# A change to a kernel

A Trainium2 kernel in raw Bass for eight cores. Each change is traced through the code before it is run; then its result is given, and at the end why.

## The inputs

From the reference program:

~~~python
kernel_name = 'mk_conv_preact_d2_conv_nhwc256_b5a441'
_drawn_inputs = setup_inputs
def setup_inputs(seed: int = 0):
    np.random.seed(seed)
    _w = jnp.asarray
    def _rec_inputs():
        import jax
        import jax.numpy as jnp
        _gk = jax.random.key(seed)
        x = -8.268e-05 + 0.9999 * jax.random.normal(jax.random.fold_in(_gk, 1), (16, 112, 112, 256), jnp.float32)
        return x
    x = _rec_inputs()
    def _L0_conv_setup():
        import jax, jax.numpy as jnp
        import numpy as np
        @jax.custom_vjp
        def ste_sign(x):
            return jnp.where(x >= 0, jnp.ones((), x.dtype), -jnp.ones((), x.dtype))
        def _ste_fwd(x):
            return (ste_sign(x), x)
        def _ste_bwd(x, g):
            return (g * (jnp.abs(x) <= 1).astype(g.dtype),)
        ste_sign.defvjp(_ste_fwd, _ste_bwd)
        key = jax.random.key(seed)
        k1, k2 = jax.random.split(key)
        x = jax.random.normal(k1, (16, 112, 112, 256), dtype=jnp.float32)
        kernel = jax.random.normal(k2, (3, 3, 256, 1), dtype=jnp.float32) * 0.1
        return {'x': x, 'kernel': kernel}
    _L0_conv_all = _L0_conv_setup()
    _L0_conv_in = {k: v for k, v in _L0_conv_all.items() if k in ('kernel', )}
    del _L0_conv_all
    def _L1_conv_setup():
        import jax, jax.numpy as jnp
        import numpy as np
        @jax.custom_vjp
        def ste_sign(x):
            return jnp.where(x >= 0, jnp.ones((), x.dtype), -jnp.ones((), x.dtype))
        def _ste_fwd(x):
            return (ste_sign(x), x)
        def _ste_bwd(x, g):
            return (g * (jnp.abs(x) <= 1).astype(g.dtype),)
        ste_sign.defvjp(_ste_fwd, _ste_bwd)
        key = jax.random.key(seed)
        k1, k2 = jax.random.split(key)
        x = jax.random.normal(k1, (16, 112, 112, 256), dtype=jnp.float32)
        kernel = jax.random.normal(k2, (3, 3, 256, 1), dtype=jnp.float32) * 0.1
        return {'x': x, 'kernel': kernel}
    _L1_conv_all = _L1_conv_setup()
    _L1_conv_in = {k: v for k, v in _L1_conv_all.items() if k in ('kernel', )}
    del _L1_conv_all
    return {
        "x": x,
        "L0_conv_kernel": _L0_conv_in["kernel"],
        "L1_conv_kernel": _L1_conv_in["kernel"],
    }
def setup_inputs(seed=0):
    import zlib
    import numpy as np
    out = dict(_drawn_inputs(seed))
    spreads = {}
    factors = {}
    for name, (base, spread) in spreads.items():
        noise = np.random.default_rng([zlib.crc32(name.encode()), seed]).standard_normal(out[name].shape)
        drawn = base * np.exp(spread * noise) if base else spread * noise
        out[name] = jnp.asarray(drawn.astype(out[name].dtype))
    for name, factor in factors.items():
        out[name] = (out[name] * factor).astype(out[name].dtype)
    return out
~~~

## The kernel

This version passes the check below.

~~~python
from contextlib import ExitStack
import numpy as np
import concourse.bass as bass
from concourse import mybir
from concourse.bass_utils import run_bass_kernel_spmd
ALU = mybir.AluOpType
ACT = mybir.ActivationFunctionType
F32 = mybir.dt.float32
BF16 = mybir.dt.bfloat16
FP8 = mybir.dt.float8e4
U32 = mybir.dt.uint32
NCORES = 8
N, H, W, C = 16, 112, 112, 256
GROUP = 8
CC = C // NCORES
GROUPS = CC // GROUP
ITEMS = GROUPS * N
BLOCK = 4
BLOCKS = ITEMS // BLOCK
LAYERS = 2
TAPS = 3
M = 128
PITCH = H + 1
GROUP_BANDS = GROUP * TAPS * PITCH
FIRST_BANDS = GROUP_BANDS + M - PITCH
BANDS = GROUPS * GROUP_BANDS
BAND_W = BANDS + M - PITCH
ROW_W = M + BANDS + M
BAND_ROW = TAPS * PITCH
COPIES = 28
BUFFERS = 7
SLOTS = 4
SLOT_PITCH = 128
MEAN1_AT = W
MEANS0_AT = W + 1
PAIR = 2
AHEAD = 3
HALF = GROUP // 2
SINGLE_BLOCKS = 3
SINGLE = SINGLE_BLOCKS * BLOCK
BETWEEN = 6
EARLY_BLOCKS = 4
LEAD = 6
GAIN_FROM = 3
BY_SCALAR = (1, 3)
COMPARE_LEAD = 3
WARM_UP = (45, 12, 22)
RING = 2
SUMS = 16
PAIRS = SUMS // PAIR
STORE_ITEMS = 2
HALVED = 2
CONSTANTS = 2 + 2 * LAYERS
DMA = 16
def sign_conv_kernel(nc, x, k, out):
    band_rows = nc.dram_tensor("band_rows", [LAYERS * COPIES, ROW_W], FP8, kind="Internal").ap()
    with ExitStack() as ctx:
        def sb(name, shape, dt):
            return ctx.enter_context(nc.sbuf_tensor(name, shape, dt))
        def sem(name):
            return ctx.enter_context(nc.semaphore(name))
        blocks = sb("blocks", [H, BUFFERS, BLOCK, GROUP, W], F32)
        bands = [sb(f"bands{layer}", [H + layer, BAND_W], FP8) for layer in range(LAYERS)]
        signs = [sb(f"signs{layer}", [H + layer, RING, GROUP, W + 2], BF16) for layer in range(LAYERS)]
        unread = [sb(f"unread{layer}", [H, RING, GROUP, W], BF16) for layer in range(LAYERS)]
        pair_sums = sb("pair_sums", [H, PAIRS, 1 + PAIR], F32)
        other_totals = sb("other_totals", [H, SUMS], F32)
        means0 = sb("means0", [H, 2, PAIR], F32)
        conv_sums = sb("conv_sums", [H, SUMS], F32)
        compared = sb("compared", [H, GROUP, W], BF16)
        averager = sb("averager", [H, H], F32)
        idle = sb("idle", [H, M], BF16)
        taps = sb("taps", [CC, LAYERS, TAPS, TAPS], F32)
        tap_rows = sb("tap_rows", [CC, LAYERS * BAND_ROW + 2], FP8)
        zeros = sb("zeros", [LAYERS * COPIES, M], FP8)
        tap_sums = sb("tap_sums", [CC, 3, TAPS], F32)
        sum_rows = sb("sum_rows", [CC, TAPS, PITCH], FP8)
        slots = ctx.enter_context(nc.psum_tensor("slots", [M, SLOTS, GROUP, SLOT_PITCH], F32))
        taps_loaded = sem("taps_loaded")
        idle_set = sem("idle_set")
        zeros_set = sem("zeros_set")
        taps_signed = sem("taps_signed")
        taps_placed = sem("taps_placed")
        tap_sums_ready = sem("tap_sums_ready")
        sum_rows_ready = sem("sum_rows_ready")
        first_rows_stored = [sem(f"first_rows_stored{layer}") for layer in range(LAYERS)]
        other_rows_stored = [sem(f"other_rows_stored{layer}") for layer in range(LAYERS)]
        first_bands = [sem(f"first_bands{layer}") for layer in range(LAYERS)]
        other_bands = [sem(f"other_bands{layer}") for layer in range(LAYERS)]
        constants_set = sem("constants_set")
        first_loaded = [sem(f"first_loaded{i}") for i in range(SINGLE)]
        loaded = [sem(f"loaded{b}") for b in range(BUFFERS)]
        stored = [sem(f"stored{b}") for b in range(BUFFERS)]
        image_sum_ready = sem("image_sum_ready")
        conv_sum_ready = sem("conv_sum_ready")
        own_mean0_ready = sem("own_mean0_ready")
        means_ready = sem("means_ready")
        means0_taken = sem("means0_taken")
        sign_ready = [sem("sign0_ready"), sem("sign1_ready")]
        conv_ready = [sem("conv0_ready"), sem("conv1_ready")]
        added = sem("added")
        totals_ready = sem("totals_ready")
        compared_ready = sem("compared_ready")
        def item(i):
            b, j = divmod(i, BLOCK)
            return blocks[:, b % BUFFERS, j, :, :]
        def slot(i):
            return slots[0:H, i % SLOTS, :, 0:W]
        def carried(i):
            return (i + AHEAD) // PAIR if (i + AHEAD) % PAIR == 0 and i + AHEAD < ITEMS else None
        def taken(i):
            return i // PAIR - SLOTS // PAIR + 1
        def mean1_of(i):
            return slots[0:H, i % SLOTS, 0, MEAN1_AT:MEAN1_AT + 1]
        def carried_means0(i):
            return slots[0:H, i % SLOTS, 0, MEANS0_AT:MEANS0_AT + PAIR]
        def mean1_and_carried(i):
            return slots[0:H, i % SLOTS, 0, MEAN1_AT:MEANS0_AT + PAIR]
        def own_mean0(i):
            return slots[0:H, i % SLOTS, 0, MEANS0_AT:MEANS0_AT + 1]
        def mean0_of(i):
            return means0[:, i // PAIR % 2, i % PAIR:i % PAIR + 1]
        def by_scalar(i):
            return SINGLE <= i < ITEMS and i % BLOCK in BY_SCALAR
        def image_sum(i):
            return pair_sums[:, i // PAIR % PAIRS, 1 + i % PAIR:2 + i % PAIR]
        def conv_sum(i):
            return conv_sums[:, i % SUMS:i % SUMS + 1]
        def total_of(i):
            if carried(i) is not None:
                return pair_sums[:, carried(i) % PAIRS, 0:1]
            return other_totals[:, i % SUMS:i % SUMS + 1]
        def total_and_carried(i):
            return pair_sums[:, carried(i) % PAIRS, :]
        def sign_of(layer, i):
            return signs[layer][0:H, i % RING, :, 1:W + 1]
        def valid(i):
            return 0 <= i < ITEMS
        def store_items(b):
            return STORE_ITEMS if b + 1 < BLOCKS else 1
        def parts(i):
            return [slice(0, GROUP)] if i < ITEMS - HALVED else [slice(0, HALF), slice(HALF, GROUP)]
        def parts_before(i):
            return i + max(0, i - (ITEMS - HALVED))
        block = ctx.enter_context(nc.Block())
        @block.sync
        def _(sp):
            def load(b):
                if b >= BUFFERS:
                    sp.wait_ge(stored[b % BUFFERS], b // BUFFERS * (BLOCK // STORE_ITEMS) * DMA)
                sp.dma_start(blocks[:, b % BUFFERS, :, :, :], x[b]).then_inc(loaded[b % BUFFERS], DMA)
            def load_first(i):
                sp.dma_start(item(i), x[i // BLOCK, :, i % BLOCK, :, :]).then_inc(first_loaded[i], DMA)
            def store(i, items, channels):
                b, j = divmod(i, BLOCK)
                sp.dma_start(out[b, :, j:j + items, channels, :], blocks[:, b % BUFFERS, j:j + items, channels, :]
                             ).then_inc(stored[b % BUFFERS], DMA)
            def store_rows(layer, c0, c1, signal):
                sp.dma_start(
                    band_rows[layer * COPIES:(layer + 1) * COPIES, M + c0 * BAND_ROW:M + c1 * BAND_ROW].rearrange(
                        "r (c t) -> c r t", c=c1 - c0),
                    tap_rows[c0:c1, layer * BAND_ROW:(layer + 1) * BAND_ROW].unsqueeze(1).broadcast_to(
                        [c1 - c0, COPIES, BAND_ROW])).then_inc(signal, DMA)
            def load_bands(layer, first, end, signal):
                for h in range(0, H, COPIES):
                    start = layer * COPIES * ROW_W + M + 1 - h + first
                    src = bass.AP(band_rows.tensor, start, [[ROW_W - 1, COPIES], [1, end - first]])
                    sp.dma_start(bands[layer][h:h + COPIES, first:end], src).then_inc(signal, DMA)
            sp.dma_start(taps[:, :, :, :], k).then_inc(taps_loaded, DMA)
            load_first(0)
            load_first(1)
            sp.wait_ge(zeros_set, 2)
            for end in (0, ROW_W - M):
                sp.dma_start(band_rows[:, end:end + M], zeros[:, :]).then_inc(first_rows_stored[0], DMA)
            for layer in range(LAYERS):
                sp.wait_ge(taps_placed, (layer + 1) * TAPS)
                store_rows(layer, 0, GROUP + 1, first_rows_stored[layer])
            load_first(2)
            load_first(3)
            sp.wait_ge(first_rows_stored[0], 3 * DMA)
            load_bands(0, 0, FIRST_BANDS, first_bands[0])
            for i in range(SLOTS, BETWEEN):
                load_first(i)
            sp.wait_ge(first_rows_stored[1], DMA)
            load_bands(1, 0, FIRST_BANDS, first_bands[1])
            sp.wait_ge(sum_rows_ready, 3)
            sp.dma_start(bands[1][H:H + 1, 0:BANDS].rearrange("p (c t) -> p c t", c=CC),
                         sum_rows[:, :, :].rearrange("c d t -> c (d t)")).then_inc(first_bands[1], DMA)
            for i in range(BETWEEN, SINGLE):
                load_first(i)
            for b in range(SINGLE_BLOCKS, EARLY_BLOCKS):
                load(b)
            sp.dma_start(bands[1][H:H + 1, BANDS:], zeros[0:1, 0:BAND_W - BANDS]).then_inc(other_bands[1], DMA)
            for layer in range(LAYERS):
                store_rows(layer, GROUP + 1, CC, other_rows_stored[layer])
            load(EARLY_BLOCKS)
            for layer in range(LAYERS):
                sp.wait_ge(other_rows_stored[layer], DMA)
                load_bands(layer, FIRST_BANDS, BAND_W, other_bands[layer])
            for b in range(EARLY_BLOCKS + 1, BUFFERS):
                load(b)
            for b in range(BLOCKS):
                count = store_items(b)
                for i in range(b * BLOCK, (b + 1) * BLOCK, count):
                    for part, channels in enumerate(parts(i)):
                        sp.wait_ge(added, parts_before(i) + count + part)
                        store(i, count, channels)
                if b >= 1 and b - 1 + BUFFERS < BLOCKS:
                    load(b - 1 + BUFFERS)
            for b in range(BUFFERS):
                sp.wait_ge(stored[b], sum(len(parts(i)) for c in range(b, BLOCKS, BUFFERS)
                                          for i in range(c * BLOCK, (c + 1) * BLOCK, store_items(c))) * DMA)
        @block.gpsimd
        def _(pool):
            nc.gpsimd.memset(signs[1][96:H + 1, :, :, :], 1.0).then_inc(constants_set, 1)
            fills = [(signs[layer][0:H, :, :, edge:edge + 1], beside)
                     for layer, beside in enumerate((0.0, 0.5)) for edge in (0, W + 1)]
            fills += [(averager[:, :], 1.0 / (H * W * GROUP))]
            for count, (where, value) in enumerate(fills):
                pool.wait_ge(constants_set, count + 1)
                nc.gpsimd.memset(where, value).then_inc(constants_set, 1)
            for i in range(ITEMS):
                pool.wait_ge(conv_sum_ready, i + 1)
                if i >= SUMS:
                    pool.wait_ge(means_ready, i - SUMS + 1)
                nc.gpsimd.tensor_tensor(total_of(i), image_sum(i), conv_sum(i), ALU.subtract).then_inc(totals_ready, 1)
        @block.scalar
        def _(act):
            def sum_image(i):
                b, j = divmod(i, BLOCK)
                if i < SINGLE:
                    act.wait_ge(first_loaded[i], DMA)
                elif j == 0:
                    whole = sum(c % BUFFERS == b % BUFFERS for c in range(SINGLE_BLOCKS, b + 1))
                    act.wait_ge(loaded[b % BUFFERS], whole * DMA)
                if i >= SUMS:
                    act.wait_ge(means_ready, i - SUMS + 1)
                if i >= RING:
                    act.wait_ge(image_sum_ready, i - RING + 1)
                nc.scalar.activation(unread[0][:, i % RING, :, :], item(i), ACT.Copy,
                                     accum_out=image_sum(i)).then_inc(image_sum_ready, 1)
            def sum_conv(i):
                act.wait_ge(conv_ready[0], i + 1)
                if i >= SUMS:
                    act.wait_ge(means_ready, i - SUMS + 1)
                if i >= RING:
                    act.wait_ge(conv_sum_ready, i - RING + 1)
                nc.scalar.activation(unread[1][:, i % RING, :, :], slot(i), ACT.Copy,
                                     accum_out=conv_sum(i)).then_inc(conv_sum_ready, 1)
            def take_means(i):
                act.wait_ge(means_ready, i + 1)
                nc.scalar.copy(means0[:, carried(i) % 2, :], carried_means0(i)).then_inc(means0_taken, 1)
            def compare(i):
                act.wait_ge(means0_taken, taken(i))
                if any(map(by_scalar, range(i))):
                    act.wait_ge(sign_ready[0], max(filter(by_scalar, range(i))) + 1)
                nc.scalar.activation(compared[:, :, :], item(i), ACT.Sign, bias=mean0_of(i), scale=-1.0
                                     ).then_inc(compared_ready, 1)
            summed = SLOTS
            for i in range(summed):
                sum_image(i)
            for i in range(ITEMS):
                if i >= 1 and carried(i - 1) is not None:
                    take_means(i - 1)
                sum_conv(i)
                end = min(summed + (1 if i < GAIN_FROM else 2), i + 1 + LEAD, ITEMS)
                for j in range(summed, end):
                    sum_image(j)
                summed = end
                if by_scalar(i + COMPARE_LEAD):
                    compare(i + COMPARE_LEAD)
        @block.vector
        def _(dve):
            nc.vector.memset(idle[:, :].bitcast(U32), 0).then_inc(idle_set, 1)
            nc.vector.memset(tap_rows[:, :].bitcast(U32), 0).then_inc(zeros_set, 1)
            nc.vector.memset(zeros[:, :].bitcast(U32), 0).then_inc(zeros_set, 1)
            dve.wait_ge(taps_loaded, DMA)
            nc.vector.tensor_scalar(taps[:, :, :, :], taps[:, :, :, :], 0.0, 0.5,
                                    ALU.is_ge, ALU.subtract).then_inc(taps_signed, 1)
            dve.wait_ge(taps_signed, 1)
            dve.wait_ge(zeros_set, 2)
            for layer in range(LAYERS):
                row = tap_rows[:, layer * BAND_ROW:(layer + 1) * BAND_ROW].rearrange("c (d t) -> c d t", d=TAPS)
                for dy in range(TAPS):
                    nc.vector.tensor_scalar(row[:, :, TAPS - 1 - dy], taps[:, layer, dy, :],
                                            -4.0, None, ALU.mult, saturate=False).then_inc(taps_placed, 1)
            upper, lower, whole = (tap_sums[:, s, :] for s in range(3))
            nc.vector.tensor_tensor(upper, taps[:, 1, 0, :], taps[:, 1, 1, :], ALU.add).then_inc(tap_sums_ready, 1)
            nc.vector.tensor_tensor(lower, taps[:, 1, 1, :], taps[:, 1, 2, :], ALU.add).then_inc(tap_sums_ready, 1)
            dve.wait_ge(tap_sums_ready, 2)
            nc.vector.tensor_tensor(whole, upper, taps[:, 1, 2, :], ALU.add).then_inc(tap_sums_ready, 1)
            dve.wait_ge(tap_sums_ready, 3)
            nc.vector.tensor_scalar(sum_rows[:, :, :], whole.unsqueeze(2).broadcast_to([CC, TAPS, PITCH]),
                                    2.0, None, ALU.mult, saturate=False).then_inc(sum_rows_ready, 1)
            dve.wait_ge(sum_rows_ready, 1)
            nc.vector.tensor_scalar(sum_rows[:, :, 0], lower, 2.0, None, ALU.mult,
                                    saturate=False).then_inc(sum_rows_ready, 1)
            nc.vector.tensor_scalar(sum_rows[:, :, H - 1], upper, 2.0, None, ALU.mult,
                                    saturate=False).then_inc(sum_rows_ready, 1)
            dve.wait_ge(constants_set, CONSTANTS)
            def sign0(i):
                if i < SLOTS:
                    dve.wait_ge(own_mean0_ready, i + 1)
                else:
                    dve.wait_ge(means0_taken, taken(i))
                if i >= RING:
                    dve.wait_ge(conv_ready[0], i - RING + 1)
                if by_scalar(i):
                    dve.wait_ge(compared_ready, sum(map(by_scalar, range(i + 1))))
                    nc.vector.tensor_scalar(sign_of(0, i), compared[:, :, :], 0.0, 0.5,
                                            ALU.is_le, ALU.subtract).then_inc(sign_ready[0], 1)
                else:
                    mean = own_mean0(i) if i < SLOTS else mean0_of(i)
                    nc.vector.tensor_scalar(sign_of(0, i), item(i), mean, 0.5,
                                            ALU.is_ge, ALU.subtract).then_inc(sign_ready[0], 1)
            def bit1(i):
                dve.wait_ge(means_ready, i + 1)
                if i >= RING:
                    dve.wait_ge(conv_ready[1], i - RING + 1)
                nc.vector.scalar_tensor_tensor(sign_of(1, i), slot(i), mean1_of(i), item(i),
                                               ALU.add, ALU.is_le).then_inc(sign_ready[1], 1)
            def add(i):
                for part, channels in enumerate(parts(i)):
                    dve.wait_ge(conv_ready[1], parts_before(i) + 1 + part)
                    nc.vector.tensor_tensor(item(i)[:, channels, :], item(i)[:, channels, :], slot(i)[:, channels, :],
                                            ALU.subtract).then_inc(added, 1)
            for t in range(-1, ITEMS + 3):
                if valid(t + 1):
                    sign0(t + 1)
                if valid(t - 2):
                    bit1(t - 2)
                if valid(t - 3):
                    add(t - 3)
        @block.tensor
        def _(pe):
            def warm_up(count):
                for _ in range(count):
                    nc.tensor.matmul(slots[:, SLOTS - 1, 0, :], idle[:, :], idle[:, :], start=True, stop=True,
                                     skip_group_check=True)
            def bring_own_mean0(i):
                pe.wait_ge(image_sum_ready, i + 1)
                nc.tensor.matmul(own_mean0(i), averager[:, :], image_sum(i),
                                 start=True, stop=True, skip_group_check=True).then_inc(own_mean0_ready, 1)
            def means(i):
                pe.wait_ge(totals_ready, i + 1)
                if carried(i) is None:
                    where, what = mean1_of(i), total_of(i)
                else:
                    pe.wait_ge(image_sum_ready, (carried(i) + 1) * PAIR)
                    where, what = mean1_and_carried(i), total_and_carried(i)
                nc.tensor.matmul(where, averager[:, :], what,
                                 start=False, stop=True, skip_group_check=True).then_inc(means_ready, 1)
            def take_slot(i):
                if i >= SLOTS:
                    pe.wait_ge(added, i - SLOTS + 1)
            def conv(layer, i):
                g = i // N
                if i == 0:
                    pe.wait_ge(first_bands[layer], (H // COPIES + layer) * DMA)
                elif i == N:
                    pe.wait_ge(other_bands[layer], (H // COPIES + layer) * DMA)
                pe.wait_ge(sign_ready[layer], i + 1)
                for c in range(GROUP):
                    for dx in range(TAPS):
                        at = ((g * GROUP + c) * TAPS + dx) * PITCH
                        last = nc.tensor.matmul(
                            slots[:, i % SLOTS, c, 0:W], bands[layer][:, at:at + M],
                            signs[layer][:, i % RING, c, dx:dx + W],
                            start=(layer == 0 and c % HALF == 0 and dx == 0), stop=(layer == 1 and dx == TAPS - 1),
                            skip_group_check=True)
                    if layer == 1 and any(c + 1 == channels.stop for channels in parts(i)):
                        last.then_inc(conv_ready[1], 1)
                if layer == 0:
                    last.then_inc(conv_ready[0], 1)
            pe.wait_ge(idle_set, 1)
            warm_up(WARM_UP[0])
            pe.wait_ge(constants_set, CONSTANTS)
            for i in range(len(WARM_UP) - 1):
                bring_own_mean0(i)
                warm_up(WARM_UP[i + 1])
            bring_own_mean0(SLOTS - 2)
            for t in range(ITEMS + 3):
                if valid(t - 3):
                    conv(1, t - 3)
                if valid(t):
                    take_slot(t)
                    conv(0, t)
                if t == 0:
                    bring_own_mean0(SLOTS - 1)
                if valid(t - 1):
                    means(t - 1)
def build_program():
    nc = bass.Bass("TRN2", target_bir_lowering=False)
    x = nc.dram_tensor("x", [BLOCKS, H, BLOCK, GROUP, W], F32, kind="ExternalInput").ap()
    k = nc.dram_tensor("k", [CC, LAYERS, TAPS, TAPS], F32, kind="ExternalInput").ap()
    out = nc.dram_tensor("out", [BLOCKS, H, BLOCK, GROUP, W], F32, kind="ExternalOutput").ap()
    sign_conv_kernel(nc, x, k, out)
    return nc
def kernel(x, L0_conv_kernel, L1_conv_kernel):
    x = np.asarray(x).reshape(N // BLOCK, BLOCK, H, W, NCORES, GROUPS, GROUP).transpose(4, 5, 0, 2, 1, 6, 3)
    x = np.ascontiguousarray(x).reshape(NCORES, BLOCKS, H, BLOCK, GROUP, W)
    k = np.stack([np.asarray(a).reshape(TAPS, TAPS, C).transpose(2, 0, 1)
                  for a in (L0_conv_kernel, L1_conv_kernel)], axis=1)
    in_maps = [{"x": x[c], "k": np.ascontiguousarray(k[c * CC:(c + 1) * CC])} for c in range(NCORES)]
    res = run_bass_kernel_spmd(build_program(), in_maps, core_ids=list(range(NCORES)))
    out = np.stack([res.results[c]["out"] for c in range(NCORES)])
    out = out.reshape(NCORES, GROUPS, N // BLOCK, H, BLOCK, GROUP, W).transpose(2, 4, 3, 6, 0, 1, 5)
    return np.ascontiguousarray(out).reshape(N, H, W, C)
~~~

## The check

Each version is built for the chip and then run in the instruction-level simulator with its race detector on. The run must end, and the outputs must be finite and agree with the reference within bounds. A version can fail by a data race, a semaphore race, a deadlock, NaN or inf, wrong values, a read of memory that it has not written, or a refusal by the build. The simulator fills memory that was never written with NaN and refuses most reads of bytes that still belong to an earlier tile.

## Change 1, to the kernel above

~~~diff
--- before.py
+++ after.py
@@ -9,6 +9,7 @@
 BF16 = mybir.dt.bfloat16
 FP8 = mybir.dt.float8e4
 U32 = mybir.dt.uint32
+BYTE = mybir.dt.uint8
 NCORES = 8
 N, H, W, C = 16, 112, 112, 256
 GROUP = 8
@@ -21,12 +22,13 @@
 TAPS = 3
 M = 128
 PITCH = H + 1
-GROUP_BANDS = GROUP * TAPS * PITCH
-FIRST_BANDS = GROUP_BANDS + M - PITCH
-BANDS = GROUPS * GROUP_BANDS
+BAND_ROW = TAPS * PITCH
+CHANNEL_BANDS = LAYERS * BAND_ROW
+FIRST_BANDS = GROUP * CHANNEL_BANDS + M - PITCH
+BANDS = CC * CHANNEL_BANDS
 BAND_W = BANDS + M - PITCH
 ROW_W = M + BANDS + M
-BAND_ROW = TAPS * PITCH
+HALF_CC = CC // 2
 COPIES = 28
 BUFFERS = 7
 SLOTS = 4
@@ -38,8 +40,6 @@
 HALF = GROUP // 2
 SINGLE_BLOCKS = 3
 SINGLE = SINGLE_BLOCKS * BLOCK
-BETWEEN = 6
-EARLY_BLOCKS = 4
 LEAD = 6
 GAIN_FROM = 3
 BY_SCALAR = (1, 3)
@@ -53,14 +53,14 @@
 CONSTANTS = 2 + 2 * LAYERS
 DMA = 16
 def sign_conv_kernel(nc, x, k, out):
-    band_rows = nc.dram_tensor("band_rows", [LAYERS * COPIES, ROW_W], FP8, kind="Internal").ap()
+    band_rows = nc.dram_tensor("band_rows", [COPIES, ROW_W], BYTE, kind="Internal").ap()
     with ExitStack() as ctx:
         def sb(name, shape, dt):
             return ctx.enter_context(nc.sbuf_tensor(name, shape, dt))
         def sem(name):
             return ctx.enter_context(nc.semaphore(name))
         blocks = sb("blocks", [H, BUFFERS, BLOCK, GROUP, W], F32)
-        bands = [sb(f"bands{layer}", [H + layer, BAND_W], FP8) for layer in range(LAYERS)]
+        bands = sb("bands", [H + 1, BAND_W], FP8)
         signs = [sb(f"signs{layer}", [H + layer, RING, GROUP, W + 2], BF16) for layer in range(LAYERS)]
         unread = [sb(f"unread{layer}", [H, RING, GROUP, W], BF16) for layer in range(LAYERS)]
         pair_sums = sb("pair_sums", [H, PAIRS, 1 + PAIR], F32)
@@ -71,10 +71,10 @@
         averager = sb("averager", [H, H], F32)
         idle = sb("idle", [H, M], BF16)
         taps = sb("taps", [CC, LAYERS, TAPS, TAPS], F32)
-        tap_rows = sb("tap_rows", [CC, LAYERS * BAND_ROW + 2], FP8)
-        zeros = sb("zeros", [LAYERS * COPIES, M], FP8)
+        tap_rows = sb("tap_rows", [CC, CHANNEL_BANDS + 2], FP8)
+        zeros = sb("zeros", [COPIES, M], FP8)
         tap_sums = sb("tap_sums", [CC, 3, TAPS], F32)
-        sum_rows = sb("sum_rows", [CC, TAPS, PITCH], FP8)
+        sum_rows = sb("sum_rows", [CC, CHANNEL_BANDS + 2], FP8)
         slots = ctx.enter_context(nc.psum_tensor("slots", [M, SLOTS, GROUP, SLOT_PITCH], F32))
         taps_loaded = sem("taps_loaded")
         idle_set = sem("idle_set")
@@ -83,10 +83,11 @@
         taps_placed = sem("taps_placed")
         tap_sums_ready = sem("tap_sums_ready")
         sum_rows_ready = sem("sum_rows_ready")
-        first_rows_stored = [sem(f"first_rows_stored{layer}") for layer in range(LAYERS)]
-        other_rows_stored = [sem(f"other_rows_stored{layer}") for layer in range(LAYERS)]
-        first_bands = [sem(f"first_bands{layer}") for layer in range(LAYERS)]
-        other_bands = [sem(f"other_bands{layer}") for layer in range(LAYERS)]
+        first_rows_stored = sem("first_rows_stored")
+        other_rows_stored = sem("other_rows_stored")
+        first_bands = sem("first_bands")
+        other_bands = sem("other_bands")
+        sums_row = sem("sums_row")
         constants_set = sem("constants_set")
         first_loaded = [sem(f"first_loaded{i}") for i in range(SINGLE)]
         loaded = [sem(f"loaded{b}") for b in range(BUFFERS)]
@@ -155,49 +156,9 @@
                 b, j = divmod(i, BLOCK)
                 sp.dma_start(out[b, :, j:j + items, channels, :], blocks[:, b % BUFFERS, j:j + items, channels, :]
                              ).then_inc(stored[b % BUFFERS], DMA)
-            def store_rows(layer, c0, c1, signal):
-                sp.dma_start(
-                    band_rows[layer * COPIES:(layer + 1) * COPIES, M + c0 * BAND_ROW:M + c1 * BAND_ROW].rearrange(
-                        "r (c t) -> c r t", c=c1 - c0),
-                    tap_rows[c0:c1, layer * BAND_ROW:(layer + 1) * BAND_ROW].unsqueeze(1).broadcast_to(
-                        [c1 - c0, COPIES, BAND_ROW])).then_inc(signal, DMA)
-            def load_bands(layer, first, end, signal):
-                for h in range(0, H, COPIES):
-                    start = layer * COPIES * ROW_W + M + 1 - h + first
-                    src = bass.AP(band_rows.tensor, start, [[ROW_W - 1, COPIES], [1, end - first]])
-                    sp.dma_start(bands[layer][h:h + COPIES, first:end], src).then_inc(signal, DMA)
-            sp.dma_start(taps[:, :, :, :], k).then_inc(taps_loaded, DMA)
-            load_first(0)
-            load_first(1)
-            sp.wait_ge(zeros_set, 2)
-            for end in (0, ROW_W - M):
-                sp.dma_start(band_rows[:, end:end + M], zeros[:, :]).then_inc(first_rows_stored[0], DMA)
-            for layer in range(LAYERS):
-                sp.wait_ge(taps_placed, (layer + 1) * TAPS)
-                store_rows(layer, 0, GROUP + 1, first_rows_stored[layer])
-            load_first(2)
-            load_first(3)
-            sp.wait_ge(first_rows_stored[0], 3 * DMA)
-            load_bands(0, 0, FIRST_BANDS, first_bands[0])
-            for i in range(SLOTS, BETWEEN):
+            for i in range(SINGLE):
                 load_first(i)
-            sp.wait_ge(first_rows_stored[1], DMA)
-            load_bands(1, 0, FIRST_BANDS, first_bands[1])
-            sp.wait_ge(sum_rows_ready, 3)
-            sp.dma_start(bands[1][H:H + 1, 0:BANDS].rearrange("p (c t) -> p c t", c=CC),
-                         sum_rows[:, :, :].rearrange("c d t -> c (d t)")).then_inc(first_bands[1], DMA)
-            for i in range(BETWEEN, SINGLE):
-                load_first(i)
-            for b in range(SINGLE_BLOCKS, EARLY_BLOCKS):
-                load(b)
-            sp.dma_start(bands[1][H:H + 1, BANDS:], zeros[0:1, 0:BAND_W - BANDS]).then_inc(other_bands[1], DMA)
-            for layer in range(LAYERS):
-                store_rows(layer, GROUP + 1, CC, other_rows_stored[layer])
-            load(EARLY_BLOCKS)
-            for layer in range(LAYERS):
-                sp.wait_ge(other_rows_stored[layer], DMA)
-                load_bands(layer, FIRST_BANDS, BAND_W, other_bands[layer])
-            for b in range(EARLY_BLOCKS + 1, BUFFERS):
+            for b in range(SINGLE_BLOCKS, BUFFERS):
                 load(b)
             for b in range(BLOCKS):
                 count = store_items(b)
@@ -256,6 +217,30 @@
                     act.wait_ge(sign_ready[0], max(filter(by_scalar, range(i))) + 1)
                 nc.scalar.activation(compared[:, :, :], item(i), ACT.Sign, bias=mean0_of(i), scale=-1.0
                                      ).then_inc(compared_ready, 1)
+            def store_rows(c0, c1, signal):
+                act.dma_start(
+                    band_rows[:, M + c0 * CHANNEL_BANDS:M + c1 * CHANNEL_BANDS].rearrange("r (c t) -> c r t", c=c1 - c0),
+                    tap_rows[c0:c1, 0:CHANNEL_BANDS].bitcast(BYTE).unsqueeze(1).broadcast_to([c1 - c0, COPIES, CHANNEL_BANDS])
+                ).then_inc(signal, DMA)
+            def load_bands(first, end, signal):
+                for h in range(0, H, COPIES):
+                    src = bass.AP(band_rows.tensor, M + 1 - h + first, [[ROW_W - 1, COPIES], [1, end - first]])
+                    act.dma_start(bands[h:h + COPIES, first:end].bitcast(BYTE), src).then_inc(signal, DMA)
+            act.dma_start(taps[:, :, :, :], k).then_inc(taps_loaded, DMA)
+            act.wait_ge(zeros_set, 2)
+            for end in (0, ROW_W - M):
+                act.dma_start(band_rows[:, end:end + M], zeros[:, :].bitcast(BYTE)).then_inc(first_rows_stored, DMA)
+            act.wait_ge(taps_placed, LAYERS * TAPS)
+            store_rows(0, HALF_CC, first_rows_stored)
+            store_rows(HALF_CC, CC, other_rows_stored)
+            act.wait_ge(first_rows_stored, 3 * DMA)
+            load_bands(0, FIRST_BANDS, first_bands)
+            act.wait_ge(sum_rows_ready, 3)
+            act.dma_start(bands[H:H + 1, 0:BANDS].bitcast(BYTE).rearrange("p (c t) -> p c t", c=CC),
+                          sum_rows[:, 0:CHANNEL_BANDS].bitcast(BYTE)).then_inc(sums_row, DMA)
+            act.dma_start(bands[H:H + 1, BANDS:].bitcast(BYTE), zeros[0:1, 0:BAND_W - BANDS].bitcast(BYTE)).then_inc(sums_row, DMA)
+            act.wait_ge(other_rows_stored, DMA)
+            load_bands(FIRST_BANDS, BAND_W, other_bands)
             summed = SLOTS
             for i in range(summed):
                 sum_image(i)
@@ -274,6 +259,7 @@
             nc.vector.memset(idle[:, :].bitcast(U32), 0).then_inc(idle_set, 1)
             nc.vector.memset(tap_rows[:, :].bitcast(U32), 0).then_inc(zeros_set, 1)
             nc.vector.memset(zeros[:, :].bitcast(U32), 0).then_inc(zeros_set, 1)
+            nc.vector.memset(sum_rows[:, :].bitcast(U32), 0).then_inc(zeros_set, 1)
             dve.wait_ge(taps_loaded, DMA)
             nc.vector.tensor_scalar(taps[:, :, :, :], taps[:, :, :, :], 0.0, 0.5,
                                     ALU.is_ge, ALU.subtract).then_inc(taps_signed, 1)
@@ -290,12 +276,14 @@
             dve.wait_ge(tap_sums_ready, 2)
             nc.vector.tensor_tensor(whole, upper, taps[:, 1, 2, :], ALU.add).then_inc(tap_sums_ready, 1)
             dve.wait_ge(tap_sums_ready, 3)
-            nc.vector.tensor_scalar(sum_rows[:, :, :], whole.unsqueeze(2).broadcast_to([CC, TAPS, PITCH]),
+            sums = sum_rows[:, BAND_ROW:CHANNEL_BANDS].rearrange("c (d t) -> c d t", d=TAPS)
+            dve.wait_ge(zeros_set, 3)
+            nc.vector.tensor_scalar(sums, whole.unsqueeze(2).broadcast_to([CC, TAPS, PITCH]),
                                     2.0, None, ALU.mult, saturate=False).then_inc(sum_rows_ready, 1)
             dve.wait_ge(sum_rows_ready, 1)
-            nc.vector.tensor_scalar(sum_rows[:, :, 0], lower, 2.0, None, ALU.mult,
+            nc.vector.tensor_scalar(sums[:, :, 0], lower, 2.0, None, ALU.mult,
                                     saturate=False).then_inc(sum_rows_ready, 1)
-            nc.vector.tensor_scalar(sum_rows[:, :, H - 1], upper, 2.0, None, ALU.mult,
+            nc.vector.tensor_scalar(sums[:, :, H - 1], upper, 2.0, None, ALU.mult,
                                     saturate=False).then_inc(sum_rows_ready, 1)
             dve.wait_ge(constants_set, CONSTANTS)
             def sign0(i):
@@ -356,15 +344,17 @@
             def conv(layer, i):
                 g = i // N
                 if i == 0:
-                    pe.wait_ge(first_bands[layer], (H // COPIES + layer) * DMA)
+                    pe.wait_ge(first_bands, H // COPIES * DMA)
+                    if layer == 1:
+                        pe.wait_ge(sums_row, 2 * DMA)
                 elif i == N:
-                    pe.wait_ge(other_bands[layer], (H // COPIES + layer) * DMA)
+                    pe.wait_ge(other_bands, H // COPIES * DMA)
                 pe.wait_ge(sign_ready[layer], i + 1)
                 for c in range(GROUP):
                     for dx in range(TAPS):
-                        at = ((g * GROUP + c) * TAPS + dx) * PITCH
+                        at = (((g * GROUP + c) * LAYERS + layer) * TAPS + dx) * PITCH
                         last = nc.tensor.matmul(
-                            slots[:, i % SLOTS, c, 0:W], bands[layer][:, at:at + M],
+                            slots[:, i % SLOTS, c, 0:W], bands[0:H + layer, at:at + M],
                             signs[layer][:, i % RING, c, dx:dx + W],
                             start=(layer == 0 and c % HALF == 0 and dx == 0), stop=(layer == 1 and dx == TAPS - 1),
                             skip_group_check=True)
~~~

### Trace

1. Inventory, in the diff's order.
   - Constants: `BYTE`, `CHANNEL_BANDS`, `HALF_CC` are new. `BAND_ROW` moves. `FIRST_BANDS`, `BANDS` and what derives from them change. `GROUP_BANDS`, `BETWEEN`, `EARLY_BLOCKS` go.
   - `band_rows` becomes [COPIES, ROW_W] uint8. The two `bands` tensors become one of H+1 partitions. `zeros` shrinks to 28 rows and `sum_rows` becomes [CC, 680].
   - Semaphores: the four per-layer lists become single ones, and `sums_row` is new.
   - Sync: taps, rows and bands DMAs leave; only the x loads stay.
   - Scalar: those DMAs and their waits arrive ahead of `sum_image(0)`.
   - Vector: a third memset on `zeros_set`, a `wait_ge(zeros_set, 3)`, and sums written to the second half of `sum_rows`.
   - Tensor: new waits, new `at`, stationary operand `bands[0:H + layer, at:at + M]`.

2. Numbers. BAND_ROW = 3·113 = 339 and CHANNEL_BANDS = 678. FIRST_BANDS = 8·678 + 15 = 5439. BANDS = 32·678 = 21696, BAND_W = 21711, ROW_W = 21952. SBUF: two tensors of 10863 bytes become one of 21711, and `sum_rows` grows by 341 bytes, so growth is small.

3. Does every window stay in its loaded part? `at = (((g * GROUP + c) * LAYERS + layer) * TAPS + dx) * PITCH`. First trip: at = 0, window 0..128. Last of group 0 (c=7, layer 1, dx 2): 47·113 = 5311, ending at 5439 = FIRST_BANDS exactly. Group 1, c=0, layer 0 starts at 48·113 = 5424, which crosses both parts; `conv(0, 16)` waits for `other_bands`, and its first part was awaited at i = 0. Last: 191·113 = 21583, ending at 21711 = BAND_W.

4. Does the diagonal read of `band_rows` meet only written bytes? Partition h+r of `bands` reads row r from column 129 − h − r + first. First part: lowest column is 129 − 84 − 27 = 18, highest end 129 + 5439 = 5568. Columns 0..128 are zeros; channels 0..15 fill 128..10976. The wait `first_rows_stored, 3 * DMA` covers both zero DMAs and that store, and those are all the DMAs on the semaphore, so 48 means all landed. Second part: 5457 to 21840. Channels 16..31 fill 10976..21824, guarded by `other_rows_stored`, and the tail zeros from 21824 are among the three already awaited. All written and ordered.

5. The other-half store is in flight while the first loads read. Columns 10976..21824 against 18..5568 in each row: no byte in common. The flat ranges interleave over the 28 rows, so only a byte-inexact detector would object. The earlier version also left its other-row store unordered with first-band reads over interleaved flat ranges. No actual overlap exists here.

6. Are the band values right? `bands[h, at+m]` holds row offset m + 1 − h of the tap block. Taps sit at t = 2 − dy, so a nonzero needs h = m − 1 + dy, the wanted input row. For m = 0, h = 111 the offset is −110, which falls at t = 3 of the preceding block: zero. For m = 111, h = 0 it is 112: the last zero. The preceding block may now belong to the other layer, but only t = 0..2 are nonzero anywhere, so interleaving adds nothing. Layers lie as layer 0 then 1 in `tap_rows`, matching `at`.

7. Sums row. `sums = sum_rows[:, BAND_ROW:CHANNEL_BANDS]` is the layer 1 half, at (2·channel+1)·339 in partition H, again matching `at`. m = 0 gets `lower` (dy 1 and 2), m = 111 gets `upper`. Columns 112..127 of a window only feed PSUM partitions that `slot` never reads. The layer 0 half comes from the new memset, and layer 0 reads 112 partitions, so it does not reach row H at all.

8. Vector ordering. The memset view is 680/4 = 170 words, a whole count. Does the sums write follow the memset? `dve.wait_ge(zeros_set, 3)` stands before it. The edge overwrites follow `wait_ge(sum_rows_ready, 1)`. Scalar waits for 3 before its DMA.

9. Could `act.wait_ge(zeros_set, 2)` be met by the wrong memsets, now that there are three? All come from one engine whose queue is strict FIFO, as the Trainium skill's PSUM page states, so value 2 comes from `tap_rows` and `zeros`. The third memset touches other bytes. `taps_placed` is awaited at its full 6.

10. Row H DMAs. Destination [1, 32, 678] against source [32, 678]: equal element counts, with the destination walking bytes inside one partition and the source taking partitions from dim 0. The tail copies 15 bytes from `zeros[0:1]`. Both count on `sums_row`, awaited at 32 before `conv(1, 0)`, which is the sole total. They hit partition 112, while band loads hit 0..111.

11. Legality. Both sides of every moved DMA are uint8 after `bitcast`, so there is no cast; plain DMAs from Scalar are allowed on HWDGE, and casts would not be. Descriptor runs are small: 16·28 in each row store, 28 long rows in a band load. Matmul operands both start at partition 0, with K 112 or 113 on both, `signs[1]` having 113 partitions. One-byte fp8 starts such as offset 339 need no alignment.

12. Waits removed from sync: `zeros_set`, `taps_placed`, `first_rows_stored`, `sum_rows_ready`, `other_rows_stored`. Each has a twin on scalar. The x loads never depended on them. Loads 3..6 use fresh buffers. Block 7 goes to buffer 0 after `stored[0]` reaches 32, which two stores of block 0 supply. `loaded[0]` is then awaited at 16.

13. Can scalar's early waits close a cycle? Scalar issues the taps DMA first, then waits on vector results. Vector up to the sums needs only `taps_loaded`. Next it waits on `constants_set`, incremented by gpsimd without scalar. `own_mean0_ready` needs `image_sum(0)`, reached once `other_rows_stored` lands, a DMA with no upstream engine. Tensor waits on `image_sum_ready`, which holds nothing scalar needs before it. The chain runs forward only.

14. Names. `BETWEEN`, `EARLY_BLOCKS` and `GROUP_BANDS` are used nowhere in the remaining lines. `k`, `taps`, `zeros` and `bands` are visible inside the scalar block.

15. Weighing. Geometry, values and waits all close. The riskiest new access is the read of `band_rows` by `load_bands(0, FIRST_BANDS, ...)` beside the unfinished second store; `store_rows(HALF_CC, CC, ...)` starts at column 10976, past 5568. The forecast is that the version passes, with a small residue for detector granularity and the bitcast views.

Verdict before the run: it passes the check (chance of passing: 88 in 100).

### Result

The version passed the check.

## Why change 1 passed

A near version read memory that it had not written, or went out of bounds:

~~~text
RuntimeError: Attempt to read data for sbuf tensor bands (id: 7) accessed memory that's partially uninitialized
~~~

From that version to this one (the hunks that bear on the fault; 3 others are left out):

~~~diff
--- before.py
+++ after.py
@@ -74,5 +75,5 @@
         zeros = sb("zeros", [COPIES, M], FP8)
         tap_sums = sb("tap_sums", [CC, 3, TAPS], F32)
-        sum_rows = sb("sum_rows", [CC, TAPS, PITCH], FP8)
+        sum_rows = sb("sum_rows", [CC, CHANNEL_BANDS + 2], FP8)
         slots = ctx.enter_context(nc.psum_tensor("slots", [M, SLOTS, GROUP, SLOT_PITCH], F32))
         taps_loaded = sem("taps_loaded")
@@ -236,7 +237,7 @@
             load_bands(0, FIRST_BANDS, first_bands)
             act.wait_ge(sum_rows_ready, 3)
-            act.dma_start(bands[H:H + 1, 0:BANDS].rearrange("p (c t) -> p c t", c=CC)[:, :, BAND_ROW:],
-                          sum_rows[:, :, :].rearrange("c d t -> c (d t)")).then_inc(sums_row, DMA)
-            act.dma_start(bands[H:H + 1, BANDS:], zeros[0:1, 0:BAND_W - BANDS]).then_inc(sums_row, DMA)
+            act.dma_start(bands[H:H + 1, 0:BANDS].bitcast(BYTE).rearrange("p (c t) -> p c t", c=CC),
+                          sum_rows[:, 0:CHANNEL_BANDS].bitcast(BYTE)).then_inc(sums_row, DMA)
+            act.dma_start(bands[H:H + 1, BANDS:].bitcast(BYTE), zeros[0:1, 0:BAND_W - BANDS].bitcast(BYTE)).then_inc(sums_row, DMA)
             act.wait_ge(other_rows_stored, DMA)
             load_bands(FIRST_BANDS, BAND_W, other_bands)
@@ -259,4 +260,5 @@
             nc.vector.memset(tap_rows[:, :].bitcast(U32), 0).then_inc(zeros_set, 1)
             nc.vector.memset(zeros[:, :].bitcast(U32), 0).then_inc(zeros_set, 1)
+            nc.vector.memset(sum_rows[:, :].bitcast(U32), 0).then_inc(zeros_set, 1)
             dve.wait_ge(taps_loaded, DMA)
             nc.vector.tensor_scalar(taps[:, :, :, :], taps[:, :, :, :], 0.0, 0.5,
@@ -275,10 +277,12 @@
             nc.vector.tensor_tensor(whole, upper, taps[:, 1, 2, :], ALU.add).then_inc(tap_sums_ready, 1)
             dve.wait_ge(tap_sums_ready, 3)
-            nc.vector.tensor_scalar(sum_rows[:, :, :], whole.unsqueeze(2).broadcast_to([CC, TAPS, PITCH]),
+            sums = sum_rows[:, BAND_ROW:CHANNEL_BANDS].rearrange("c (d t) -> c d t", d=TAPS)
+            dve.wait_ge(zeros_set, 3)
+            nc.vector.tensor_scalar(sums, whole.unsqueeze(2).broadcast_to([CC, TAPS, PITCH]),
                                     2.0, None, ALU.mult, saturate=False).then_inc(sum_rows_ready, 1)
             dve.wait_ge(sum_rows_ready, 1)
-            nc.vector.tensor_scalar(sum_rows[:, :, 0], lower, 2.0, None, ALU.mult,
+            nc.vector.tensor_scalar(sums[:, :, 0], lower, 2.0, None, ALU.mult,
                                     saturate=False).then_inc(sum_rows_ready, 1)
-            nc.vector.tensor_scalar(sum_rows[:, :, H - 1], upper, 2.0, None, ALU.mult,
+            nc.vector.tensor_scalar(sums[:, :, H - 1], upper, 2.0, None, ALU.mult,
                                     saturate=False).then_inc(sum_rows_ready, 1)
             dve.wait_ge(constants_set, CONSTANTS)
~~~

The layer 1 windows were the likeliest place to break. A window is M = 128 columns wide but the pitch is 113. For channel 0, layer 1, `dx` = 2, `at` = 5·113 = 565, and the window 565..693 takes 15 bytes from 678 on, the layer 0 half of channel 1. Layer 1 reads `bands[0:H + layer, at:at + M]`, so partition 112 is included.

Below column `BANDS` the near version wrote that partition only through `[:, :, BAND_ROW:]`, leaving 678..1016 unwritten there. Its message names `bands` as "partially uninitialized". It does not name the matmul; the likely one is this first such window in `conv(1, 0)`.

Here the DMA copies all 678 bytes of `sum_rows[:, 0:CHANNEL_BANDS]` per channel. The added `memset` on `sum_rows` gives the layer 0 half zeros, and `pe.wait_ge(sums_row, 2 * DMA)` orders the read. The last window, 21583..21711, ends in the 15 bytes copied from `zeros`.

The rule comes from the message and the check: every byte that an operand of such a matmul reads must have been written, even where its result is unused. Before the change, each channel's sums in `bands[1]` were followed by the next channel's, so nothing was missing.

On a chip. No chip run of this version is shown, and a pass in the simulator leaves that open.

The trace in hindsight. The real risk was closed only in pieces. Step 7 says "The layer 0 half comes from the new memset", which is the protecting write, and step 10 counts the full 678 bytes and the wait for 32. No step says that a layer 1, `dx` = 2 window reads 15 bytes of the next channel's layer 0 half on row H. Step 15 ranks the `band_rows` overlap as riskiest instead.

Step 1 is false in "only the x loads stay": sync also keeps the `out` stores and the final `stored` waits. Step 11 is false in "Both sides of every moved DMA are uint8 after `bitcast`": the moved `act.dma_start(taps[:, :, :, :], k)` is F32 on both sides, and `band_rows` is declared uint8. No moved DMA casts, so the step's conclusion holds. Step 13 is loose in "a DMA with no upstream engine": the store on `other_rows_stored` is issued behind `act.wait_ge(taps_placed, LAYERS * TAPS)`, which the vector engine meets, so the chain still runs forward. The other counts agree on recount. The pass settles for the simulator the doubts about detector granularity in step 5 and about the bitcast views.

To carry over. When two layers' bands are interleaved in one tensor and windows are wider than their pitch, check on every partition the matmul reads that the overhang into the neighbour's half has been written.
